# Edge stage, Pool queue: a one-byte memset with its own semaphore takes the place of the drain between consecutive indirect row gathers

A Trainium2 kernel in raw Bass, reviewed for correctness before it was run.

## The reference

~~~python
import numpy as np
import jax
import jax.numpy as jnp
def _softmax(x, axis=-1):
    return jax.nn.softmax(x, axis=axis)
def _gelu(x):
    return jax.nn.gelu(x, approximate=True)
def _silu(x):
    return jax.nn.silu(x)
def _sigmoid(x):
    return jax.nn.sigmoid(x)
def _layernorm(x, axis=-1, eps=1e-05):
    m = jnp.mean(x, axis=axis, keepdims=True)
    v = jnp.var(x, axis=axis, keepdims=True)
    return (x - m) / jnp.sqrt(v + eps)
def _scatter_add(tgt, idx, src, axis=0):
    return tgt.at[idx].add(src)
def _segment_sum(src, seg, n):
    return jax.ops.segment_sum(src, seg, n)
kernel_name = 'mk_gnn_preln_d1_gnn_r8_7d2c9c'
def setup_inputs(seed: int=0):
    np.random.seed(seed)
    _w = jnp.asarray
    def _rec_inputs():
        import jax
        import jax.numpy as jnp
        _gk = jax.random.key(seed)
        x = -0.000202 + 1 * jax.random.normal(jax.random.fold_in(_gk, 1), (6250, 128), jnp.float32)
        src = jax.random.randint(jax.random.fold_in(_gk, 2), (100000,), 0, 6250, jnp.int32)
        dst = jnp.minimum((6250 * jax.random.uniform(jax.random.fold_in(_gk, 3), (100000,)) ** 2.0).astype(jnp.int32), 49999)
        _o = jnp.argsort(dst, stable=True)
        src = src[_o]
        dst = dst[_o]
        edge_type_8 = jax.random.randint(jax.random.fold_in(_gk, 12), (100000,), 0, 8, jnp.int32)
        node_type_8 = jax.random.randint(jax.random.fold_in(_gk, 13), (6250,), 0, 8, jnp.int32)
        return (x, src, dst, edge_type_8, node_type_8)
    x, src, dst, edge_type_8, node_type_8 = _rec_inputs()
    def _L0_gnn_setup():
        import jax, jax.numpy as jnp
        import numpy as np
        N = 6250
        E = 50000
        HID = 128
        H = 8
        HS = HID // H
        TN = 8
        R = 8
        L = 2
        OUT = 128
        EPS = 1e-05
        SQRT_D = float(np.sqrt(HS))
        def typed_linear(x, types, W):
            out = jnp.zeros((x.shape[0], W.shape[-1]), x.dtype)
            for t in range(W.shape[0]):
                out = out + jnp.where((types == t)[:, None], x @ W[t], 0.0)
            return out
        def rel_apply(h, etype, W):
            out = jnp.zeros_like(h)
            for r in range(W.shape[1]):
                out = out + jnp.where((etype == r)[:, None, None], jnp.einsum('ehi,hio->eho', h, W[:, r]), 0.0)
            return out
        def gt_layer(x, src, dst, ntype, etype, Wk, Wq, Wv, Wa, pri, Watt, Wmsg, skip, g, b):
            n = x.shape[0]
            k = typed_linear(x, ntype, Wk).reshape(n, H, HS)
            q = typed_linear(x, ntype, Wq).reshape(n, H, HS)
            v = typed_linear(x, ntype, Wv).reshape(n, H, HS)
            k_j, q_i, v_j = (k[src], q[dst], v[src])
            kw = rel_apply(k_j, etype, Watt)
            a = (kw * q_i).sum(-1) * pri[:, etype].T / SQRT_D
            amax = jax.ops.segment_max(a, dst, num_segments=n)
            ex = jnp.exp(a - amax[dst])
            den = jax.ops.segment_sum(ex, dst, num_segments=n)
            alpha = ex / (den[dst] + 1e-16)
            m = rel_apply(v_j, etype, Wmsg)
            agg = jax.ops.segment_sum(alpha[..., None] * m, dst, num_segments=n)
            out = jax.nn.silu(typed_linear(agg.reshape(n, HID), ntype, Wa))
            al = jax.nn.sigmoid(skip[ntype])[:, None]
            out = out * al + x * (1.0 - al)
            mu = out.mean(-1, keepdims=True)
            var = ((out - mu) ** 2).mean(-1, keepdims=True)
            return (out - mu) / jnp.sqrt(var + EPS) * g + b
        key = jax.random.key(seed)
        ks = jax.random.split(key, 12)
        s = 1.0 / np.sqrt(HID)
        sh = 1.0 / np.sqrt(HS)
        return {'x': jax.random.normal(ks[0], (N, HID), jnp.float32), 'edge_index': jax.random.randint(ks[1], (2, E), 0, N, dtype=jnp.int32), 'ntype': jax.random.randint(ks[2], (N,), 0, TN, dtype=jnp.int32), 'etype': jax.random.randint(ks[3], (E,), 0, R, dtype=jnp.int32), 'Wk': jax.random.normal(ks[4], (L, TN, HID, HID), jnp.float32) * s, 'Wq': jax.random.normal(ks[5], (L, TN, HID, HID), jnp.float32) * s, 'Wv': jax.random.normal(ks[6], (L, TN, HID, HID), jnp.float32) * s, 'Wa': jax.random.normal(ks[7], (L, TN, HID, HID), jnp.float32) * s, 'pri': jnp.ones((L, H, R), jnp.float32), 'Watt': jax.random.normal(ks[8], (L, H, R, HS, HS), jnp.float32) * sh, 'Wmsg': jax.random.normal(ks[9], (L, H, R, HS, HS), jnp.float32) * sh, 'skip': jnp.ones((L, TN), jnp.float32), 'ln_g': jnp.ones((L, HID), jnp.float32), 'ln_b': jnp.zeros((L, HID), jnp.float32), 'Wff': jax.random.normal(ks[10], (HID, OUT), jnp.float32) * s, 'bff': jnp.zeros((OUT,), jnp.float32)}
    _L0_gnn_all = _L0_gnn_setup()
    _L0_gnn_in = {k: v for k, v in _L0_gnn_all.items() if k in ('Wk', 'Wq', 'Wv', 'Wa', 'pri', 'Watt', 'Wmsg', 'skip', 'ln_g', 'ln_b', 'Wff', 'bff')}
    del _L0_gnn_all
    return {'x': x, 'src': src, 'dst': dst, 'edge_type_8': edge_type_8, 'node_type_8': node_type_8, 'L0_gnn_Wk': _L0_gnn_in['Wk'], 'L0_gnn_Wq': _L0_gnn_in['Wq'], 'L0_gnn_Wv': _L0_gnn_in['Wv'], 'L0_gnn_Wa': _L0_gnn_in['Wa'], 'L0_gnn_pri': _L0_gnn_in['pri'], 'L0_gnn_Watt': _L0_gnn_in['Watt'], 'L0_gnn_Wmsg': _L0_gnn_in['Wmsg'], 'L0_gnn_skip': _L0_gnn_in['skip'], 'L0_gnn_ln_g': _L0_gnn_in['ln_g'], 'L0_gnn_ln_b': _L0_gnn_in['ln_b'], 'L0_gnn_Wff': _L0_gnn_in['Wff'], 'L0_gnn_bff': _L0_gnn_in['bff']}
def reference(x, src, dst, edge_type_8, node_type_8, L0_gnn_Wk, L0_gnn_Wq, L0_gnn_Wv, L0_gnn_Wa, L0_gnn_pri, L0_gnn_Watt, L0_gnn_Wmsg, L0_gnn_skip, L0_gnn_ln_g, L0_gnn_ln_b, L0_gnn_Wff, L0_gnn_bff):
    import jax
    import jax.numpy as jnp
    def _L0_gnn_ref(x, edge_index, ntype, etype, Wk, Wq, Wv, Wa, pri, Watt, Wmsg, skip, ln_g, ln_b, Wff, bff):
        import jax, jax.numpy as jnp
        import numpy as np
        N = 6250
        E = 50000
        HID = 128
        H = 8
        HS = HID // H
        TN = 8
        R = 8
        L = 2
        OUT = 128
        EPS = 1e-05
        SQRT_D = float(np.sqrt(HS))
        def typed_linear(x, types, W):
            out = jnp.zeros((x.shape[0], W.shape[-1]), x.dtype)
            for t in range(W.shape[0]):
                out = out + jnp.where((types == t)[:, None], x @ W[t], 0.0)
            return out
        def rel_apply(h, etype, W):
            out = jnp.zeros_like(h)
            for r in range(W.shape[1]):
                out = out + jnp.where((etype == r)[:, None, None], jnp.einsum('ehi,hio->eho', h, W[:, r]), 0.0)
            return out
        def gt_layer(x, src, dst, ntype, etype, Wk, Wq, Wv, Wa, pri, Watt, Wmsg, skip, g, b):
            n = x.shape[0]
            k = typed_linear(x, ntype, Wk).reshape(n, H, HS)
            q = typed_linear(x, ntype, Wq).reshape(n, H, HS)
            v = typed_linear(x, ntype, Wv).reshape(n, H, HS)
            k_j, q_i, v_j = (k[src], q[dst], v[src])
            kw = rel_apply(k_j, etype, Watt)
            a = (kw * q_i).sum(-1) * pri[:, etype].T / SQRT_D
            amax = jax.ops.segment_max(a, dst, num_segments=n)
            ex = jnp.exp(a - amax[dst])
            den = jax.ops.segment_sum(ex, dst, num_segments=n)
            alpha = ex / (den[dst] + 1e-16)
            m = rel_apply(v_j, etype, Wmsg)
            agg = jax.ops.segment_sum(alpha[..., None] * m, dst, num_segments=n)
            out = jax.nn.silu(typed_linear(agg.reshape(n, HID), ntype, Wa))
            al = jax.nn.sigmoid(skip[ntype])[:, None]
            out = out * al + x * (1.0 - al)
            mu = out.mean(-1, keepdims=True)
            var = ((out - mu) ** 2).mean(-1, keepdims=True)
            return (out - mu) / jnp.sqrt(var + EPS) * g + b
        src, dst = (edge_index[0], edge_index[1])
        emb = x
        for l in range(L):
            emb = gt_layer(emb, src, dst, ntype, etype, Wk[l], Wq[l], Wv[l], Wa[l], pri[l], Watt[l], Wmsg[l], skip[l], ln_g[l], ln_b[l])
        return emb @ Wff + bff
    edge_index = jnp.stack([src, dst])
    h = jnp.maximum(_layernorm(x, axis=-1), 0.0)
    x = x + _L0_gnn_ref(h, edge_index, node_type_8, edge_type_8, L0_gnn_Wk, L0_gnn_Wq, L0_gnn_Wv, L0_gnn_Wa, L0_gnn_pri, L0_gnn_Watt, L0_gnn_Wmsg, L0_gnn_skip, L0_gnn_ln_g, L0_gnn_ln_b, L0_gnn_Wff, L0_gnn_bff)
    return x
_drawn_inputs = setup_inputs
def setup_inputs(seed=0):
    import zlib
    import numpy as np
    out = dict(_drawn_inputs(seed))
    spreads = {'L0_gnn_pri': (1.0, 0.2),
     'L0_gnn_skip': (1.0, 0.2),
     'L0_gnn_ln_g': (1.0, 0.2),
     'L0_gnn_ln_b': (0.0, 0.1),
     'L0_gnn_bff': (0.0, 0.1)}
    factors = {}
    for name, (base, spread) in spreads.items():
        noise = np.random.default_rng([zlib.crc32(name.encode()), seed]).standard_normal(out[name].shape)
        drawn = base * np.exp(spread * noise) if base else spread * noise
        out[name] = jnp.asarray(drawn.astype(out[name].dtype))
    for name, factor in factors.items():
        out[name] = (out[name] * factor).astype(out[name].dtype)
    return out
~~~

## The kernel before

This version passed the check below.

Parts that the change does not touch are left out, as marked.

~~~python
import concourse.bass as bass
from concourse import mybir
from contextlib import ExitStack
F32 = mybir.dt.float32
BF16 = mybir.dt.bfloat16
I32 = mybir.dt.int32
ALU = mybir.AluOpType
ACT = mybir.ActivationFunctionType
AX = mybir.AxisListType
P = 128
N = 6250
E = 100000
D = 128
H = 8
HS = D // H
TN = 8
R = 8
L = 2
NT = 50
NP = NT * P
TT = N // P + TN
AWAY = 1e6
G = 14
GH = G * H
B = 56
U = 3
T = B * G
EP = T * P
Q = 112
K7 = T // Q
W = K7 * P
NB = 16
BIG = 1e30
EPS = 1e-5
NOWHERE = 200
# ... lines 36 to 44 left out
def constants(nc, sb, sem, weights):
# ... lines 46 to 63 left out
    with nc.sbuf_tensor("iota_i", [P, P], I32) as iota_i, nc.Block() as block:
# ... lines 65 to 101 left out
def edge_lists(nc, c, sem, x, ntype, dst, src, etype, edge_dst, edge_key, unsorted, tab, scratch, weights):
    full = E // W
    rest = E - full * W
    EVEN = 96
    s = Signals(sem, "lists")
    with ExitStack() as st:
        sb = lambda n, sh, d=F32: st.enter_context(nc.sbuf_tensor(n, sh, d))
        pb = lambda n, sh: st.enter_context(nc.psum_tensor(n, sh, F32))
# ... lines 110 to 270 left out
def edge_sort(nc, c, sem, edge_dst, edge_key, unsorted, slots):
    s = Signals(sem, "sort")
    C1, C2 = 10, 6
    with ExitStack() as st:
        sb = lambda n, sh, d=F32: st.enter_context(nc.sbuf_tensor(f"s_{n}", sh, d))
# ... lines 276 to 281 left out
        ps = st.enter_context(nc.psum_tensor("s_ps", [P, P], F32))
        ps1 = st.enter_context(nc.psum_tensor("s_ps1", [P, 1], F32))
# ... lines 284 to 394 left out
def edge_tables(nc, c, sem, x, edge_dst, edge_key, tab, scratch):
    s = Signals(sem, "tables")
    with ExitStack() as st:
        sb = lambda n, sh, d=F32: st.enter_context(nc.sbuf_tensor(n, sh, d))
# ... lines 399 to 416 left out
        ps_t = [st.enter_context(nc.psum_tensor(f"e_ps_t{u}", [P, K7 + 1, P], F32)) for u in range(2)]
        ps_h = st.enter_context(nc.psum_tensor("e_ps_h", [P, NT], F32))
        ps_s = st.enter_context(nc.psum_tensor("e_ps_s", [P, 256], F32))
        ps_slot = st.enter_context(nc.psum_tensor("e_ps_slot", [P, 512], F32))
        LOADS = 2
        TL = TT // LOADS
        x_in = [s[f"x_in{n}"] for n in range(LOADS)]
        HALF = B // 2
# ... lines 425 to 578 left out
FLAG_STEPS = (10, 20, 30, 40)
def node_stage(nc, c, s, own, spent, l, tab, scratch, acc, weights, out):
    first, last = l == 0, l == L
    KV, NQ, AG = 3, 3, 4
    ABOUT = 4
    GROUPS = -(-NT // ABOUT)
    HALF_R = R * 2 * HS
# ... lines 586 to 590 left out
    with ExitStack() as st:
        sb = lambda n, sh, d=F32: st.enter_context(nc.sbuf_tensor(f"n{l}_{n}", sh, d))
        pb = lambda n, sh: st.enter_context(nc.psum_tensor(f"n{l}_{n}", sh, F32))
# ... lines 594 to 629 left out
        with nc.Block(no_gpsimd_drain=True) as block:
# ... lines 631 to 648 left out
            def _(dve):
# ... lines 650 to 673 left out
                def kind(i, ahead):
                    four = regs[i // 4 % 3]
                    if ahead and i % 4 == 0:
                        dve.reg_load(four, tab["tile_type"][0:1, i:i + 4])
                    return dve.snap(four[i % 4], min_val=0, max_val=TN - 1)
# ... lines 679 to 759 left out
                def step(i):
                    if last and real(i):
                        result(i)
                    if real(i + 10) and not first:
                        linear_of(i + 10)
                    if real(i + 2) and not last:
                        weights_of(i + 2)
                    if last and real(i + 9):
                        residual(i + 9)
                    if real(i + 8) and not first:
                        gate(i + 8)
                    if last and real(i + 1):
                        biased(i + 1)
                    if real(i) and not last:
                        rows_out(i, 2)
                        rows_out(i, 3)
                    if first and i in FLAG_STEPS:
                        flags(FLAG_STEPS.index(i))
                    if real(i + 8) and not first:
                        mix(i + 8)
                    if real(i + 3) and (i + 3) % 4 == 0:
                        inverses((i + 3) // 4)
                    if real(i + 3) and not first:
                        normalise(i + 3)
                    if real(i + 8):
# ... lines 785 to 791 left out
            def _(act):
# ... lines 793 to 842 left out
                def step(i):
                    if real(i) and not last:
                        rows_out(i, 0)
                        rows_out(i, 1)
                    if real(i + 1) and not last:
                        projected(i + 1)
                        queries_out(i + 1)
                    if real(i + 2):
                        rows_turned(i + 2)
                    if real(i + 4) and (i + 4) % 4 == 0:
                        root((i + 4) // 4)
                    if real(i + 3) and first:
                        normed(i + 3)
                    if real(i + 9) and not first:
                        silu(i + 9)
                    if real(i + 10) and not first:
                        sums_turned(i + 10)
                over(step)
            @block.tensor
            def _(pe):
# ... lines 863 to 918 left out
                def step(i):
                    if real(i) and not last:
                        relate(i)
                    if real(i + 1) and not last:
                        project(i + 1)
                    if real(i + 9) and not first:
                        linear(i + 9)
                    if real(i + 2):
                        turn_rows(i + 2)
                    if real(i + 10) and not first:
                        turn_sums(i + 10)
                    if real(i + 1) and last:
                        finish(i + 1)
                over(step)
            @block.gpsimd
            def _(pool):
# ... lines 935 to 942 left out
                    g.indirect_dma_start(out=ag[i % AG][:, :], out_offset=None, in_=scratch["agg"][:, :], in_offset=at(tab["slot"], i),
                                         bounds_check=NP - 1, oob_is_err=False).then_inc(ag_in[i % AG], 16)
                def put_q(i):
                    pool.wait_ge(s["q_sb"], i + 1)
                    g.indirect_dma_start(out=scratch["q"][:, :], out_offset=at(tab["slot"], i), in_=q_sb[i % NQ][:, :], in_offset=None,
                                         bounds_check=NP - 1, oob_is_err=False).then_inc(q_put[i % NQ], 16)
                def put_kv(i):
                    pool.wait_ge(s["kv_a"], 2 * i + 2)
                    pool.wait_ge(s["kv_v"], 2 * i + 2)
                    g.indirect_dma_start(out=scratch["kv"].rearrange("(n r) d -> n (r d)", r=R), out_offset=at(tab["id"], i),
                                         in_=kv[i % KV][:, :, :, :].rearrange("p r a d -> p (r a d)"), in_offset=None,
                                         bounds_check=N - 1, oob_is_err=False).then_inc(kv_put[i % KV], 16)
                def put_out(i):
                    pool.wait_ge(s["y"], i + 1)
                    g.indirect_dma_start(out=out[:, :], out_offset=at(tab["id"], i), in_=y[i % NQ][:, :], in_offset=None,
                                         bounds_check=N - 1, oob_is_err=False).then_inc(q_put[i % NQ], 16)
                if not first:
                    for i in range(AG - 1):
                        gather(i)
                def step(i):
                    if real(i + 9 + AG) and not first:
                        gather(i + 9 + AG)
                    if real(i):
                        if last:
                            put_out(i)
                        else:
                            put_kv(i)
                    if real(i + 1) and not last:
                        put_q(i + 1)
                over(step)
                for u in range(NQ):
                    pool.wait_ge(q_put[u], count(q_put, u, len(range(u, TT, NQ))))
                if not last:
                    for u in range(KV):
                        pool.wait_ge(kv_put[u], count(kv_put, u, len(range(u, TT, KV))))
FOUR = 4
SIZES = (G,) * (B - 1) + (14,)
BATCHES = len(SIZES)
FIRST = tuple(sum(SIZES[:b]) for b in range(BATCHES + 1))
FOURS = tuple(tuple(range(g, min(g + FOUR, n)) for g in range(0, n, FOUR)) for n in SIZES)
GROUP = tuple(sum(len(fours) for fours in FOURS[:b]) for b in range(BATCHES + 1))
UNTIL = tuple(FIRST[b] + four[-1] + 1 for b in range(BATCHES) for four in FOURS[b])
def edge_stage(nc, c, s, rows_in, spent, l, tab, scratch, acc, weights):
    q_in = [s[f"q_in{u}"] for u in range(2)]
    ranks_in = [s[f"ranks_in{u}"] for u in range(2)]
    EARLY = 8
    with ExitStack() as st:
        sb = lambda n, sh, d=F32: st.enter_context(nc.sbuf_tensor(f"g{l}_{n}", sh, d))
        pb = lambda n, sh: st.enter_context(nc.psum_tensor(f"g{l}_{n}", sh, F32))
        rows = [sb(f"rows{j}", [P, G, 2 * D]) for j in range(U)]
        qw = [sb(f"qw{u}", [P, G, D]) for u in range(2)]
        rank_row = sb("rank_row", [P, G * P], BF16)
        hot_t = [sb(f"hot_t{u}", [P, G, P]) for u in range(2)]
        hot = [sb(f"hot{j}", [P, G, P]) for j in range(U)]
        score = sb("score", [P, G, H])
        top, shifted, exp_t, total, alpha = (sb(n, [GH, P]) for n in ("top", "shifted", "exp_t", "total", "alpha"))
        ends = sb("ends", [GH, 4, G])
        tops, sums_of = sb("tops", [H, T + 1]), sb("sums_of", [H, T + 1])
        before, joint, coeff, add = (sb(n, [H, G]) for n in ("before", "joint", "coeff", "add"))
        below, grown, part, share = (sb(n, [H, 2, G]) for n in ("below", "grown", "part", "share"))
        whole = sb("whole", [H, G])
        seam = sb("seam", [GH, P + 1], BF16)
        same = sb("same", [GH, P + 1], BF16)
        scale = [sb(f"scale{u}", [P, 2, G]) for u in range(2)]
        gained = [sb(f"gained{u}", [P, FOUR]) for u in range(2)]
        ps_q = [pb(f"ps_q{u}", [P, FOUR, D]) for u in range(2)]
        ps_hot = [pb(f"ps_hot{u}", [P, FOUR, P]) for u in range(2)]
        ps_sum = [pb(f"ps_sum{u}", [P, FOUR, P]) for u in range(2)]
        ps_a, ps_b = pb("ps_a", [P, 512]), pb("ps_b", [P, 512])
        score_t, ends_ps = ps_a[0:GH, 0:P], ps_a[0:H, P:P + 4 * G]
        fwd, upto, number_ps = ps_a[0:GH, 2 * P:3 * P], ps_a[0:GH, 3 * P:4 * P], ps_a[:, 2 * P - 1:2 * P]
        inverse = fwd
        alpha_ps, scale_ps = ps_b[:, 0:GH], ps_b[:, P:P + 2 * G]
        first_top, last_top, first_sum, last_sum = (ends_ps[:, n * G:(n + 1) * G] for n in range(4))
        def over(body, more):
            for b in range(BATCHES + more):
                body(b)
        def in_flight(b):
            return tuple(b - n if 0 <= b - n < BATCHES else None for n in range(3))
        def loaded(b, late):
            return 16 * sum(max(n - EARLY, 0) if late else min(n, EARLY) for n in SIZES[b % U:b + 1:U])
        def windows(engine, regs, b, g):
            if g % 4 == 0:
                at = FIRST[b] // G * NB + FIRST[b] % G + g
                engine.reg_load(regs, tab["w0"][0:1, at:at + 4])
            return engine.snap(regs[g % 4], min_val=0, max_val=N)
        with nc.Block(no_gpsimd_drain=True) as block:
            @block.sync
            def _(sp):
                spent.clear(sp)
                regs = [sp.alloc_register(f"sp_window{l}_{k}") for k in range(4)]
                def ranks(b):
                    of = scratch["rank16"][FIRST[b] * P:FIRST[b + 1] * P].rearrange("(o w) -> o w", o=1)
                    sp.dma_start(rank_row[:, 0:SIZES[b] * P], of.to_broadcast([P, SIZES[b] * P])).then_inc(ranks_in[b % 2], 16)
                def batch(b):
                    if b >= 2:
                        sp.wait_ge(s["spread"], GROUP[b - 1])
                    for g in range(SIZES[b]):
                        w = windows(sp, regs, b, g)
                        sp.dma_start(qw[b % 2][:, g, :], scratch["q"][bass.ds(w, P), :]).then_inc(q_in[b % 2], 16)
                    if b + 1 < BATCHES:
                        sp.wait_ge(s["hot_t"], b + 1)
                        ranks(b + 1)
                ranks(0)
                load_linears(sp, c, weights, l + 1)
                over(batch, 0)
                sp.wait_ge(c["w_in"], 16 * (3 + 4 * min(l + 1, L - 1) + (l + 1) // L))
            @block.gpsimd
            def _(pool):
                g_ = nc.gpsimd
                def batch(b):
                    for g in range(SIZES[b]):
                        if g % FOUR == 0 and b >= U:
                            pool.wait_ge(s["sums"], GROUP[b - U] + g // FOUR + 1)
                        at = FIRST[b] + g
                        if at > 0:
                            g_.drain()
                        g_.indirect_dma_start(out=rows[b % U][:, g, :], out_offset=None, in_=scratch["kv"][:, :],
                                              in_offset=bass.IndirectOffsetOnAxis(ap=tab["key"][:, at:at + 1], axis=0)).then_inc(rows_in[2 * (b % U) + (g >= EARLY)], 16)
                over(batch, 0)
            @block.vector
            def _(dve):
                v = nc.vector
                def one_hot(b):
                    n = SIZES[b]
                    dve.wait_ge(ranks_in[b % 2], 16 * (b // 2 + 1))
                    if b >= 2:
                        dve.wait_ge(s["spread"], GROUP[b - 1])
                        dve.wait_ge(s["turned_ps"], GROUP[b - 1])
                    v.tensor_tensor(hot_t[b % 2][:, 0:n, :].rearrange("p g e -> p (g e)"), rank_row[:, 0:n * P], number_ps.to_broadcast([P, n * P]),
                                    ALU.is_equal).then_inc(s["hot_t"], 1)
                def products(b, k):
                    four = FOURS[b][k]
                    if k == 0:
                        dve.wait_ge(rows_in[2 * (b % U)], loaded(b, False))
                    if k * FOUR == EARLY:
                        dve.wait_ge(rows_in[2 * (b % U) + 1], loaded(b, True))
                    half = rows[b % U][:, four[0]:four[-1] + 1, 0:D]
                    dve.wait_ge(s["spread"], GROUP[b] + k + 1)
                    v.tensor_tensor(half, half, ps_q[(GROUP[b] + k) % 2][:, 0:len(four), :], ALU.mult).then_inc(s["prod"], 1)
                def scores(b):
                    n = SIZES[b]
                    dve.wait_ge(s["prod"], GROUP[b + 1])
                    v.reduce_sum(score[:, 0:n, :], rows[b % U][:, 0:n, 0:D].rearrange("p g (h d) -> p g h d", h=H),
                                 axis=AX.X).then_inc(s["score"], 1)
                def of_tiles(a, rows_):
                    return c["tile_mask"][0:rows_, :].rearrange("p (o g) -> p o g", o=1).to_broadcast([rows_, 2, G]), \
                        a[0:rows_, 0:P:P - 1].rearrange("p (a o) -> p a o", o=1).to_broadcast([rows_, 2, G])
                def own_maxima(b):
                    m = SIZES[b] * H
                    dve.wait_ge(s["score_t"], b + 1)
                    dve.wait_ge(s["flags"], 2 * b + 2)
                    v.tensor_tensor_scan(fwd[0:m, :], seam[0:m, 0:P], score_t[0:m, :], -BIG, ALU.add, ALU.max).then_inc(s["chain"], 1)
                    dve.wait_ge(s["chain"], b * CHAIN + 1)
                    v.tensor_tensor_scan(top[0:m, ::-1], seam[0:m, 1:P + 1][:, ::-1], fwd[0:m, ::-1], -BIG, ALU.add, ALU.max).then_inc(s["chain"], 1)
                    dve.wait_ge(s["chain"], b * CHAIN + 2)
                    v.tensor_tensor(shifted[0:m, :], score_t[0:m, :], top[0:m, :], ALU.subtract).then_inc(s["shifted"], 1)
                    mask, two = of_tiles(top, m)
                    v.tensor_tensor(ends[0:m, 0:2, :], mask, two, ALU.mult).then_inc(s["ends"], 1)
                def own_shares(b):
                    m = SIZES[b] * H
                    dve.wait_ge(s["exp_t"], b + 1)
                    v.tensor_tensor_scan(upto[0:m, :], same[0:m, 0:P], exp_t[0:m, :], 0.0, ALU.mult, ALU.add).then_inc(s["chain"], 1)
                    dve.wait_ge(s["chain"], b * CHAIN + 3)
                    v.tensor_tensor_scan(total[0:m, ::-1], seam[0:m, 1:P + 1][:, ::-1], upto[0:m, ::-1], -BIG, ALU.add, ALU.max).then_inc(s["chain"], 1)
                    dve.wait_ge(s["chain"], b * CHAIN + 4)
                    mask, two = of_tiles(total, m)
                    v.tensor_tensor(ends[0:m, 2:4, :], mask, two, ALU.mult).then_inc(s["ends"], 1)
                    v.reciprocal(inverse[0:m, :], total[0:m, :]).then_inc(s["chain"], 1)
                    dve.wait_ge(s["chain"], b * CHAIN + 5)
                    v.tensor_tensor(alpha[0:m, :], exp_t[0:m, :], inverse[0:m, :], ALU.mult).then_inc(s["alpha"], 1)
                def joined_tops(b):
                    at, n = FIRST[b], SIZES[b]
                    dve.wait_ge(s["ends_ps"], b + 1)
                    v.tensor_tensor_scan(tops[:, at + 1:at + 1 + n], tab["pass"][:, at:at + n], last_top[:, 0:n],
                                         tops[:, at:at + 1], ALU.add, ALU.max).then_inc(s["chain"], 1)
                    dve.wait_ge(s["chain"], b * CHAIN + 6)
                    v.tensor_tensor(before[:, 0:n], tops[:, at:at + n], tab["new"][:, at:at + n], ALU.add).then_inc(s["chain"], 1)
                    dve.wait_ge(s["chain"], b * CHAIN + 7)
                    v.tensor_tensor(joint[:, 0:n], before[:, 0:n], first_top[:, 0:n], ALU.max).then_inc(s["chain"], 1)
                    dve.wait_ge(s["chain"], b * CHAIN + 8)
                    v.tensor_tensor(below[:, 1, 0:n], first_top[:, 0:n], joint[:, 0:n], ALU.subtract).then_inc(s["below"], 1)
                    v.tensor_tensor(below[:, 0, 0:n], before[:, 0:n], joint[:, 0:n], ALU.subtract).then_inc(s["below"], 1)
                def joined_sums(b):
                    at, n = FIRST[b], SIZES[b]
                    dve.wait_ge(s["grown"], b + 1)
                    v.scalar_tensor_tensor(out=coeff[:, 0:n], in0=tab["pass"][:, at:at + n], scalar=0.0, in1=grown[:, 0, 0:n], op0=ALU.is_equal, op1=ALU.mult).then_inc(s["chain"], 1)
                    v.scalar_tensor_tensor(out=add[:, 0:n], in0=tab["pass"][:, at:at + n], scalar=0.0, in1=grown[:, 1, 0:n], op0=ALU.is_lt, op1=ALU.max).then_inc(s["chain"], 1)
                    v.tensor_tensor(part[:, 1, 0:n], grown[:, 1, 0:n], first_sum[:, 0:n], ALU.mult).then_inc(s["chain"], 1)
                    dve.wait_ge(s["chain"], b * CHAIN + 10)
                    v.tensor_tensor(add[:, 0:n], add[:, 0:n], last_sum[:, 0:n], ALU.mult).then_inc(s["chain"], 1)
                    dve.wait_ge(s["chain"], b * CHAIN + 12)
                    v.tensor_tensor_scan(sums_of[:, at + 1:at + 1 + n], coeff[:, 0:n], add[:, 0:n], sums_of[:, at:at + 1],
                                         ALU.mult, ALU.add).then_inc(s["chain"], 1)
                    dve.wait_ge(s["chain"], b * CHAIN + 13)
                    v.tensor_tensor(part[:, 0, 0:n], grown[:, 0, 0:n], sums_of[:, at:at + n], ALU.mult).then_inc(s["chain"], 1)
                    dve.wait_ge(s["chain"], b * CHAIN + 14)
                    v.tensor_tensor(whole[:, 0:n], part[:, 0, 0:n], part[:, 1, 0:n], ALU.add).then_inc(s["chain"], 1)
                    dve.wait_ge(s["chain"], b * CHAIN + 15)
                    v.reciprocal(whole[:, 0:n], whole[:, 0:n]).then_inc(s["chain"], 1)
                    dve.wait_ge(s["chain"], b * CHAIN + 16)
                    v.tensor_tensor(share[:, :, 0:n], part[:, :, 0:n], whole[:, 0:n].rearrange("p (o g) -> p o g", o=1).to_broadcast([H, 2, n]),
                                    ALU.mult).then_inc(s["share"], 1)
                def gains(b, k):
                    four, q = FOURS[b][k], GROUP[b] + k
                    dve.wait_ge(s["scale_sb"], b + 1)
                    dve.wait_ge(s["sums"], q + 1)
                    if q >= 2:
                        dve.wait_ge(s["joined"], UNTIL[q - 2])
                    v.tensor_tensor(gained[q % 2][:, 0:len(four)], ps_sum[q % 2][:, 0:len(four), 0], scale[b % 2][:, 1, four[0]:four[-1] + 1],
                                    ALU.mult).then_inc(s["gained"], 1)
                def messages(b):
                    n = SIZES[b]
                    dve.wait_ge(s["alpha_ps"], b + 1)
                    half = rows[b % U][:, 0:n, D:2 * D].rearrange("p g (h d) -> p g h d", h=H)
                    v.tensor_tensor(half, half, alpha_ps[:, 0:n * H].rearrange("p (g h o) -> p g h o", h=H, o=1).to_broadcast([P, n, H, HS]),
                                    ALU.mult).then_inc(s["message"], 1)
                def step(b):
                    new, mid, old = in_flight(b)
                    has = lambda batch, k: batch is not None and k < len(FOURS[batch])
                    if has(new, 0):
                        products(new, 0)
                    if mid is not None:
                        own_maxima(mid)
                    if has(old, 0):
                        gains(old, 0)
                    if has(new, 1):
                        products(new, 1)
                    if b + 1 < BATCHES:
                        one_hot(b + 1)
                    if mid is not None:
                        own_shares(mid)
# ... lines 1175 to 1199 left out
            def _(act):
                a = nc.scalar
                regs = [act.alloc_register(f"act_window{l}_{k}") for k in range(4)]
                def means(b, k):
                    q = GROUP[b] + k
                    for n, g in enumerate(FOURS[b][k]):
                        w, tile = windows(act, regs, b, g), FIRST[b] + g
                        if n == 0:
                            act.wait_ge(s["gained"], q + 1)
# ... lines 1209 to 1221 left out
                def flags(b):
                    m, first = SIZES[b] * H, FIRST[b] % G * H
                    if b >= 1:
                        act.wait_ge(s["alpha"], b)
                    of_batch = tab["seam"][first:first + m, FIRST[b] // G, :]
                    a.activation(seam[0:m, :], of_batch, ACT.Copy).then_inc(s["flags"], 1)
                    a.activation(same[0:m, :], of_batch, ACT.Relu, bias=c["ones"][first:first + m, 0:1]).then_inc(s["flags"], 1)
                def step(b):
                    new, mid, old = in_flight(b)
                    has = lambda batch, k: batch is not None and k < len(FOURS[batch])
                    if mid is not None:
                        act.wait_ge(s["shifted"], mid + 1)
                        a.activation(exp_t[0:SIZES[mid] * H, :], shifted[0:SIZES[mid] * H, :], ACT.Exp).then_inc(s["exp_t"], 1)
                    if has(old, 0):
                        means(old, 0)
                    if has(new, 0):
                        turned(new, 0)
                    if has(old, 1):
                        means(old, 1)
                    if mid is not None:
                        act.wait_ge(s["below"], 2 * mid + 2)
                        a.activation(grown[:, :, 0:SIZES[mid]], below[:, :, 0:SIZES[mid]], ACT.Exp).then_inc(s["grown"], 1)
                    if has(new, 1):
                        turned(new, 1)
                    if has(old, 2):
                        means(old, 2)
                    if has(new, 2):
                        turned(new, 2)
                    if mid is not None:
                        act.wait_ge(s["scale_ps"], mid + 1)
                        a.activation(scale[mid % 2][:, :, 0:SIZES[mid]], scale_ps[:, 0:2 * SIZES[mid]].rearrange("p (a g) -> p a g", a=2), ACT.Copy).then_inc(s["scale_sb"], 1)
                    if has(old, 3):
                        means(old, 3)
                    if has(new, 3):
                        turned(new, 3)
                    if new is not None:
                        flags(new)
                over(step, 2)
                act.wait_ge(s["joined"], T)
            @block.tensor
            def _(pe):
                t = nc.tensor
                def sums(b, k):
                    q = GROUP[b] + k
                    if k == 0:
                        pe.wait_ge(s["message"], b + 1)
                        pe.wait_ge(s["turned"], GROUP[b + 1])
                    if q >= 2:
                        pe.wait_ge(s["joined"], UNTIL[q - 2])
                    for n, g in enumerate(FOURS[b][k]):
                        ins = t.matmul(ps_sum[q % 2][:, n, :], rows[b % U][:, g, D:2 * D], hot[b % U][:, g, :], start=True, stop=True)
                    ins.then_inc(s["sums"], 1)
                def turn(b, k):
                    q = GROUP[b] + k
                    if q >= 2:
                        pe.wait_ge(s["turned"], q - 1)
                    for n, g in enumerate(FOURS[b][k]):
                        ins = t.transpose(ps_hot[q % 2][:, n, :], hot_t[b % 2][:, g, :], c["ident"][:, :])
                    ins.then_inc(s["turned_ps"], 1)
                def spread(b, k):
                    q = GROUP[b] + k
                    if k == 0:
                        pe.wait_ge(q_in[b % 2], 16 * sum(SIZES[b % 2:b + 1:2]))
                        pe.wait_ge(s["hot_t"], b + 1)
                    if q >= 2:
                        pe.wait_ge(s["prod"], q - 1)
                    for n, g in enumerate(FOURS[b][k]):
                        ins = t.matmul(ps_q[q % 2][:, n, :], hot_t[b % 2][:, g, :], qw[b % 2][:, g, :], start=True, stop=True)
                    ins.then_inc(s["spread"], 1)
                def step(b):
                    new, mid, old = in_flight(b)
                    has = lambda batch, k: batch is not None and k < len(FOURS[batch])
                    for k in range(2):
                        if has(new, k):
                            spread(new, k)
                    if mid is not None:
                        m = SIZES[mid] * H
                        pe.wait_ge(s["score"], mid + 1)
                        t.transpose(score_t[0:m, :], score[:, 0:SIZES[mid], :].rearrange("p g h -> p (g h)"), c["ident"][:, :]).then_inc(s["score_t"], 1)
                    if has(old, 0):
                        sums(old, 0)
                    if has(new, 0):
                        turn(new, 0)
                    if has(new, 2):
                        spread(new, 2)
                    if has(old, 1):
                        sums(old, 1)
                    if has(new, 1):
                        turn(new, 1)
                    if mid is not None:
                        pe.wait_ge(s["ends"], 2 * mid + 2)
                        pe.wait_ge(s["alpha"], mid + 1)
                        t.matmul(ends_ps, c["head_of_row"][0:m, :], ends[0:m, :, :].rearrange("p a g -> p (a g)"), start=True, stop=True).then_inc(s["ends_ps"], 1)
                        t.transpose(alpha_ps[:, 0:m], alpha[0:m, :], c["ident"][0:m, 0:m]).then_inc(s["alpha_ps"], 1)
                    if has(new, 3):
                        spread(new, 3)
                    if has(old, 2):
                        sums(old, 2)
                    if has(new, 2):
                        turn(new, 2)
                    if has(old, 3):
                        sums(old, 3)
                    if has(new, 3):
                        turn(new, 3)
                    if mid is not None:
                        pe.wait_ge(s["share"], mid + 1)
                        t.matmul(scale_ps[:, 0:2 * SIZES[mid]], c["head_of_feature"][:, :], share[:, :, 0:SIZES[mid]], start=True, stop=True).then_inc(s["scale_ps"], 1)
                over(step, 2)
CHAIN = 16
def gnn(nc: bass.Bass, x, src, dst, edge_type_8, node_type_8, Wk, Wq, Wv, Wa, pri, Watt, Wmsg, skip, ln_g, ln_b,
        Wff, bff, out):
    weights = dict(Wk=Wk, Wq=Wq, Wv=Wv, Wa=Wa, pri=pri, Watt=Watt, Wmsg=Wmsg, skip=skip, ln_g=ln_g, ln_b=ln_b,
                   Wff=Wff, bff=bff)
    dram = lambda n, sh, d=F32: nc.dram_tensor(n, sh, d, kind="Internal").ap()
    edge_dst, edge_key = dram("edge_dst", [EP + 1], I32), dram("edge_key", [EP], I32)
    scratch = dict(w0=dram("window_starts", [B * NB], I32), agg=dram("node_agg", [NP, D]), rank16=dram("edge_rank16", [EP + G * P], BF16), new=dram("tile_new", [T], BF16),
                   pas=dram("tile_pass", [T], BF16), rows=dram("node_rows", [TT * P, D]),
                   q=dram("node_q", [NP, D]), kv=dram("node_kv", [N * R, 2 * D]))
    with ExitStack() as st:
        sb = lambda n, s, d=F32: st.enter_context(nc.sbuf_tensor(n, s, d))
        sem = lambda n: st.enter_context(nc.semaphore(n))
        c = constants(nc, sb, sem, weights)
        tab = dict(key=sb("edge_key_sb", [P, T + U * G], I32), tile_type=sb("tile_type", [1, TT], I32),
                   seam=sb("seam_flags", [GH, B, P + 1], BF16),
                   w0=sb("window_starts_sb", [1, B * NB], I32), new=sb("tile_new_sb", [H, T], BF16),
                   id=sb("node_id", [P, TT], I32), slot=sb("node_slot", [P, TT], I32), type=sb("node_type", [P, TT, TN], BF16))
        tab["pass"] = sb("tile_pass_sb", [H, T], BF16)
        unsorted = sb("unsorted", [1, 1], I32)
        tab["h"] = sb("node_h", [P, TT, D])
        early = ExitStack()
        tab["x"] = early.enter_context(nc.sbuf_tensor("node_x", [P, TT, D], F32))
        tab["ranks"] = early.enter_context(nc.sbuf_tensor("tile_ranks", [GH, B, P], BF16))
        places = ExitStack()
        tab["row_b"] = places.enter_context(nc.sbuf_tensor("row_b", [P, P], BF16))
        tab["at_place"] = places.enter_context(nc.sbuf_tensor("at_place", [P, NT, P], BF16))
        tab["in_tile"] = places.enter_context(nc.sbuf_tensor("in_tile", [P, NT, TT], BF16))
        edge_lists(nc, c, sem, x, node_type_8, dst, src, edge_type_8, edge_dst, edge_key, unsorted, tab, scratch, weights)
        edge_sort(nc, c, sem, edge_dst, edge_key, unsorted, dram("dst_slots", [NP, 1]))
        edge_tables(nc, c, sem, x, edge_dst, edge_key, tab, scratch)
        places.close()
        own = lambda name, count: [sem(f"{name}{k}") for k in range(count)]
        put = dict(kv_put=own("nodes_kv_put", 3), q_put=own("nodes_q_put", 3), ag_in=own("nodes_ag_in", 4))
        nodes, edges = Signals(sem, "nodes"), Signals(sem, "edges")
        acc = None
        for l in range(L):
            node_stage(nc, c, nodes, put, edges, l, tab, scratch, acc, weights, out)
            if l == 0:
                early.close()
                acc = sb("acc", [P, NP])
            edge_stage(nc, c, edges, own(f"edges{l}_rows_in", 2 * U), nodes, l, tab, scratch, acc, weights)
        node_stage(nc, c, nodes, put, edges, L, tab, scratch, acc, weights, out)
_INS = ["x", "src", "dst", "edge_type_8", "node_type_8"] + ["L0_gnn_" + n for n in (
    "Wk", "Wq", "Wv", "Wa", "pri", "Watt", "Wmsg", "skip", "ln_g", "ln_b", "Wff", "bff")]
def kernel(**inputs):
    import numpy as _np
    import concourse.bacc as _bacc
    from concourse.bass_utils import run_bass_kernel_spmd as _run
    nc = _bacc.Bacc("TRN2", target_bir_lowering=False, num_devices=1)
    arrays, args = {}, []
    for name in _INS:
        a = _np.ascontiguousarray(inputs[name])
        arrays[f"in_{name}"] = a
        args.append(nc.dram_tensor(f"in_{name}", a.shape, mybir.dt.from_np(a.dtype), kind="ExternalInput").ap())
    out = nc.dram_tensor("out_nodes", (N, D), F32, kind="ExternalOutput").ap()
    gnn(nc, *args, out)
    r = _run(nc, [arrays], core_ids=[0])
    return r.results[0]["out_nodes"]
~~~

## The change

The Pool engine issues 784 indirect gathers per layer, one per edge tile, and the earlier version put a full drain in front of every gather but the first. This version puts a cheap Pool instruction there instead: a memset of one byte of a small scratch tensor, counted on the semaphore `between`. Each tile of a batch and each layer has its own byte. One wait at the head of each batch keeps the rewrites of a byte in order without stopping the queue at every gather.

~~~diff
--- before.py
+++ after.py
@@ -1054,10 +1054,11 @@
                     for g in range(SIZES[b]):
                         if g % FOUR == 0 and b >= U:
                             pool.wait_ge(s["sums"], GROUP[b - U] + g // FOUR + 1)
                         at = FIRST[b] + g
-                        if at > 0:
-                            g_.drain()
+                        if g == 0 and b > 0:
+                            pool.wait_ge(s["between"], FIRST[b])
+                        g_.memset(tab["between"][0:1, l * G + g:l * G + g + 1], 0).then_inc(s["between"], 1)
                         g_.indirect_dma_start(out=rows[b % U][:, g, :], out_offset=None, in_=scratch["kv"][:, :],
                                               in_offset=bass.IndirectOffsetOnAxis(ap=tab["key"][:, at:at + 1], axis=0)).then_inc(rows_in[2 * (b % U) + (g >= EARLY)], 16)
                 over(batch, 0)
             @block.vector
@@ -1346,8 +1347,9 @@
                    w0=sb("window_starts_sb", [1, B * NB], I32), new=sb("tile_new_sb", [H, T], BF16),
                    id=sb("node_id", [P, TT], I32), slot=sb("node_slot", [P, TT], I32), type=sb("node_type", [P, TT, TN], BF16))
         tab["pass"] = sb("tile_pass_sb", [H, T], BF16)
         unsorted = sb("unsorted", [1, 1], I32)
+        tab["between"] = sb("between", [1, L * G], mybir.dt.uint8)
         tab["h"] = sb("node_h", [P, TT, D])
         early = ExitStack()
         tab["x"] = early.enter_context(nc.sbuf_tensor("node_x", [P, TT, D], F32))
         tab["ranks"] = early.enter_context(nc.sbuf_tensor("tile_ranks", [GH, B, P], BF16))
~~~

## The check

The check is the build for the chip, then a run in the instruction-level simulator with its race detector on. The run must end, and the outputs must be finite and agree with the reference within bounds. The ways it can end:

A. it passes
B. a data race: two accesses to the same memory (SBUF, PSUM or DRAM) that nothing orders, a PSUM bank conflict among them
C. a semaphore race: a wait that different increments can meet, or an increment or clear that is not ordered with a wait and can change what the wait sees
D. deadlock or hang: instructions wait on each other for ever, whether the build finds the cycle, the simulator stops, or the run times out
E. NaN or inf turns up in an output or on the way
F. wrong values: finite, but they differ from the reference by more than the check allows
G. a read of memory that was never written or still holds another tile's data, or an access out of bounds
H. the build refuses the kernel: no space, an operand or instruction that the hardware rules do not allow, or a check of the builder such as low-precision accumulation
I. the chip stops the program with an error

## The review, before the run

**Data hazards on the new scratch.** `tab["between"]` is `[1, L * G]` uint8, which is 28 bytes. The index `l * G + g` runs over 0..13 for layer 0 and 14..27 for layer 1, so it stays in bounds. Nothing reads the tensor, so only write after write matters.

- Within a batch the 14 bytes are distinct.
- Between batches, `pool.wait_ge(s["between"], FIRST[b])` waits for 14·b increments. Exactly 14·b memsets precede it, so all of them have finished before a byte is rewritten.
- Between layers the bytes differ, so no ordering is needed.

There is no data race here.

**Counts and deadlock.** Pool is the only incrementer, by one per tile, and reaches 784 per layer. The largest wait is FIRST[55] = 770. Every wait asks only for memsets already issued on the same queue, and those depend on nothing later. There is no cycle. The wait cannot be met by the wrong increments within one layer.

**Row buffers.** `rows[b % U]` is still protected by `pool.wait_ge(s["sums"], GROUP[b - U] + g // FOUR + 1)`, and arrival by `rows_in` on the vector side. Neither relation depended on the removed drain. `rows_in` is new per layer. `scratch["kv"]` is complete before the stage begins, since the node stage's Pool waits for every `kv_put`.

**Build.** Pool may write SBUF, and a one-element uint8 memset is plain. The tensor is allocated before `h` and before the `early` stack, so the order of release holds. The listed persistent and edge-stage tensors come to roughly 188 KB per partition with `acc`; 28 bytes more is unlikely to matter. One more semaphore is also unlikely to be too many.

**The end of the stage and the clear.** `between` belongs to the `edges` Signals. Those semaphores are reused in layer 1, after the next node stage has cleared them as `spent`, the way `spent.clear(sp)` does here for the nodes. Every increment must therefore be known complete before SP clears.

For the existing semaphores this holds, because some engine waits for each final value or, for the last increment of `copied`, for the final value of `joined`, which ACT raises after it:

- `chain` is waited to b·16+16.
- `gained` is waited to q+1 by ACT.
- `turned` is waited to GROUP[b+1] by PE.
- `flags` is waited to 2b+2 by DVE.
- `joined`, whose last groups no other engine awaits, gets an explicit `act.wait_ge(s["joined"], T)` after the loop.

`between` has no such wait. The last one is for 770, at the head of batch 55. The 14 memsets of that batch raise it from 770 to 784 and nobody observes those increments.

The last gathers do not help. Their `rows_in` increments report DMA data, not completion of the memset that precedes them in the queue. The Trainium skill's GPSIMD Engine Reference says consecutive Pool instructions do not wait for each other's completion across cores.

The block is opened with `nc.Block(no_gpsimd_drain=True)`, so Pool appears to be left undrained at the exit. That was harmless while Pool only issued DMAs whose semaphores were awaited. Now Pool also runs engine instructions with increments of their own. The Trainium skill's page PSUM — Partial Sum Buffer explains that sequencer-only operations wait for dispatch, not completion. A semaphore-only barrier would therefore leave the last 14 increments unordered with the clear. An increment landing after it would also let layer 1's wait for 14 pass early.

What could save it is a barrier at the block's exit that drains Pool regardless of the option; the shown code does not settle this. The explicit wait on `joined`, and the separate bytes per layer, suggest that the exit is not relied on.

**Numerics.** No arithmetic changed, so finite and correct values are expected if the run completes.

The place that deserves the least trust is the end of the Pool body, where `over(batch, 0)` returns with 14 increments unobserved.

Chances: A 0.39, B 0.05, C 0.47, D 0.02, E 0.01, F 0.01, G 0.01, H 0.03, I 0.01.

Forecast: C.

## The result

The version failed with a semaphore race.

~~~text
SemaphoreRace: SP (I-36043) clears semaphore 179:edges_between from 784 to 0 but is not ordered after these increments of it, which may then land after it:
  Pool (I-14062) (incremented it to 771)
  Pool (I-14066) (incremented it to 772)
  Pool (I-14070) (incremented it to 773)
  Pool (I-14074) (incremented it to 774)
  Pool (I-14079) (incremented it to 775)
  Pool (I-14083) (incremented it to 776)
  Pool (I-14087) (incremented it to 777)
  Pool (I-14091) (incremented it to 778)
~~~

## The repair

A later version passed the same check. Against the failing version:

~~~diff
--- before.py
+++ after.py
@@ -1055,18 +1055,19 @@
                         if g % FOUR == 0 and b >= U:
                             pool.wait_ge(s["sums"], GROUP[b - U] + g // FOUR + 1)
                         at = FIRST[b] + g
                         if g == 0 and b > 0:
                             pool.wait_ge(s["between"], FIRST[b])
                         g_.memset(tab["between"][0:1, l * G + g:l * G + g + 1], 0).then_inc(s["between"], 1)
                         g_.indirect_dma_start(out=rows[b % U][:, g, :], out_offset=None, in_=scratch["kv"][:, :],
                                               in_offset=bass.IndirectOffsetOnAxis(ap=tab["key"][:, at:at + 1], axis=0)).then_inc(rows_in[2 * (b % U) + (g >= EARLY)], 16)
                 over(batch, 0)
+                pool.wait_ge(s["between"], T)
             @block.vector
             def _(dve):
                 v = nc.vector
                 def one_hot(b):
                     n = SIZES[b]
                     dve.wait_ge(ranks_in[b % 2], 16 * (b // 2 + 1))
                     if b >= 2:
                         dve.wait_ge(s["spread"], GROUP[b - 1])
                         dve.wait_ge(s["turned_ps"], GROUP[b - 1])
~~~

## Why

The fault lies in the Pool body of `edge_stage`. The changed line `g_.memset(...).then_inc(s["between"], 1)` raises `between` once per tile. The only wait on that semaphore is `pool.wait_ge(s["between"], FIRST[b])`, taken at `g == 0` of each batch after the first.

The counts are fixed by the code. `SIZES` holds 56 entries of 14, so each layer makes 784 increments. The last wait is at the head of batch 55, for FIRST[55] = 55 · 14 = 770. The 14 memsets of that batch raise the count from 770 to 784, and nothing waits for any of them.

`between` is created through the Signals named `edges`, which `gnn` passes to the following `node_stage` as `spent`. The clear in that stage is among the lines left out; `edge_stage` clears its own `spent` with `spent.clear(sp)`. The tool reports SP clearing `179:edges_between` from 784 to 0. It names as unordered the increments to 771 and on through 778.

771 is exactly the first increment after the last wait, so these are g = 0 to 7 of batch 55. The numbering agrees. The listed Pool instructions are four apart, except between the one that reached 774 (g = 3) and the one that reached 775 (g = 4). There the gap is five, which fits the extra `pool.wait_ge(s["sums"], ...)` issued at g = 4.

Nothing else orders these increments before the clear. The block is opened with `no_gpsimd_drain=True`. The `rows_in` increments of the last gathers tell DVE that DMA data has landed, not that the memset in front of each gather has completed. In the earlier version Pool's own instructions here were drains without increments and DMAs whose counts DVE awaits, so no Pool increment was left unobserved.

The repair is one line after the loop, `pool.wait_ge(s["between"], T)`. T is 784, the final count. Pool cannot pass it until all 14 outstanding memsets have completed and raised the semaphore, so whatever Pool does next to leave the block follows every increment. That is a real ordering on the completions, so it cures the race and does not merely hide it. It cannot hang, because all 784 memsets are ahead of it in Pool's own queue.

The distinct bytes per tile and layer, the memset's dtype and the wait at each batch head are not the cause of the failure. They stand unchanged in the version that passed. So does the absence of the drain between gathers.

Some points stay open. The message lists eight increments; by the count there should be fourteen, and whether the list is cut short is not shown. Whether the clear reported follows the first or the second edge stage is not shown either. How the block's exit orders Pool with SP is not visible; the run shows only that it did not suffice in the failing version and did with the added wait. Leaving out `no_gpsimd_drain=True` instead might also order the increments; not run.

## On a chip

The Trainium skill's page PSUM — Partial Sum Buffer says a sequencer waits for dispatch and not completion; an increment that landed after the clear would leave the next layer's count too high. From the code, the visible harm would be small, because an early wait on `between` guards only repeated zero writes to bytes that nothing reads. No run on a chip is shown, and how likely a late landing is cannot be told from what is printed.

## The review in hindsight

The review was right in both letter and cause. The deciding step was to treat the clear of the reused semaphores as a reader of every increment and to ask, for each semaphore, who waits for its final value. That gave "The last one is for 770, at the head of batch 55", which matches the tool's first listed value, 771.

It also closed the tempting escape: the `rows_in` counts of the last gathers report data and not the memset. It noticed `act.wait_ge(s["joined"], T)` as the existing idiom for the same need, and the repair copies that idiom on Pool.

The doubt that kept A at 0.39 was whether the block's exit drains Pool despite the option. The printed code could not settle that, and the review said so. One small gap: where it said a late increment would let layer 1's wait pass early, it did not recall its own earlier finding that nothing reads the tensor, so that this wait guards only repeated zero writes.

## What to carry to other kernels

When an instruction gains a `then_inc` on a semaphore that is cleared and used again, compare the total of its increments with the largest wait on it. Any increments above that wait need an ordering before the clear, for instance a wait for the full count at the end of the issuing engine's body, provided the clearing engine is itself ordered after that wait. A wait at the head of each batch for the batches before it does not cover the last batch's own increments, and the arrival of a later DMA's data does not stand for the completion of an earlier compute instruction on the same queue that the engine has neither waited for nor drained.
